# A change to a kernel

A Trainium2 kernel in Tile for eight cores. Each change is traced through the code before it is run; then its result is given, and at the end why.

## The inputs

From the reference program:

~~~python
kernel_name = 'mk_cond_resid_d4_seqx_r4_3834bb'
~~~

The reference program's inputs, by name, type and shape, before any split over the cores:

~~~text
x: bfloat16 [32, 256, 256]
cond_1024: bfloat16 [32, 256]
L0_cond_Wx: bfloat16 [256, 256]
L0_cond_Wh: bfloat16 [256, 256]
L1_cond_W: bfloat16 [256, 256]
L1_cond_V: bfloat16 [256, 256]
L1_cond_alpha: bfloat16 [256]
L2_cond_W_router: bfloat16 [8, 512]
L2_cond_router_bias: bfloat16 [8]
L2_cond_s_w1: bfloat16 [2, 512, 256]
L2_cond_s_w3: bfloat16 [2, 512, 256]
L2_cond_s_w2: bfloat16 [2, 256, 512]
L2_cond_r_w1: bfloat16 [8, 256, 256]
L2_cond_r_w2: bfloat16 [8, 256, 256]
L3_cond_conv_b: bfloat16 [256]
L3_cond_Wp: bfloat16 [256, 128]
L3_cond_bp: bfloat16 [128]
L3_cond_Ws: bfloat16 [256, 64]
L3_cond_bs: bfloat16 [64]
L3_cond_A_log: bfloat16 [64]
L3_cond_dt_log: bfloat16 [64]
L3_cond_Wo: bfloat16 [64, 256]
L3_cond_bo: bfloat16 [256]
~~~

## The kernel

This version passes the check below. Parts that the changes do not touch are left out, as marked.

~~~python
import math
import numpy as np
import concourse.bass as bass
from concourse import mybir
from concourse.masks import make_identity
BF = mybir.dt.bfloat16
F32 = mybir.dt.float32
U32 = mybir.dt.uint32
OP = mybir.AluOpType
ACT = mybir.ActivationFunctionType
PSUM = bass.MemoryType.PSUM
ET = mybir.EngineType
T = 256
NB = 4
GEN = 128
NC = 16
CL = T // NC
WARM = 8
NJ = CL + WARM + 1
CHUNKS = [24] + [32] * 6 + [24, 16]
PE_NS, DVE_NS, ACT_NS, POOL_NS = 420.0, 270.0, 480.0, 520.0
ALPHA_LO = float(np.float32(np.exp(-1.0 / 5.0)))
ALPHA_HI = float(np.float32(np.exp(-1.0 / 25.0)))
def input_shard_spec():
    return {"x": (("core_a", "core_b", "hbm"), None, None)}
def kernel(tc, ins, outs):
# ... lines 27 to 29 left out
    with (
        tc.tile_pool(name="const", bufs=1) as const,
        tc.tile_pool(name="stage", bufs=2) as stage,
        tc.tile_pool(name="work", bufs=3) as work,
        tc.tile_pool(name="psl1", bufs=1, space=PSUM) as psl1,
        tc.tile_pool(name="psw", bufs=5, space=PSUM) as psw,
        tc.tile_pool(name="psa", bufs=1, space=PSUM) as psa,
        tc.manual_schedule(engines={ET.PE, ET.DVE, ET.Activation, ET.Pool}),
    ):
        MM = nc.tensor.matmul
        def mm(o, l, r, start):
            MM(o, lhsT=l, rhs=r, start=start, stop=True, skip_group_check=True)
        warm = const.tile([1, 8], F32, name="warm")
        nc.gpsimd.memset(warm[:], 0.0)
        nc.scalar.activation(out=warm[:], in_=warm[:], func=ACT.Tanh)
        ident = const.tile([128, 128], BF, name="ident")
        make_identity(nc, ident[:])
        cpx = const.tile([128, 128], BF, name="ones")
        nc.vector.memset(cpx[:], 1.0)
        negone = const.tile([1, 128], BF, name="negone")
        nc.vector.memset(negone[:], -1.0)
        onerow = const.tile([1, 512], BF, name="onerow")
        nc.vector.memset(onerow[:], 1.0)
        def load_nat(eng, name, ap, shape):
            t = const.tile(shape, BF, name=name)
            eng.dma_start(out=t[:], in_=ap)
            return t
        Wx_n = load_nat(nc.sync, "Wx_n", ins["L0_cond_Wx"].rearrange("(k p) m -> p k m", p=128), [128, 2, 256])
        Wh_n = load_nat(nc.scalar, "Wh_n", ins["L0_cond_Wh"].rearrange("(k p) m -> p k m", p=128), [128, 2, 256])
        xtok = const.tile([128, 2, NB, 256], BF, name="xtok")
# ... lines 60 to 62 left out
        cown = const.tile([NB, 256], BF, name="cown")
# ... lines 64 to 66 left out
        alp = const.tile([128, 2], BF, name="alp")
        nc.scalar.dma_start(out=alp[:], in_=ins["L1_cond_alpha"].rearrange("(k p) -> p k", p=128))
        P = [psl1.tile([128, GEN // 2, 2, NB], F32, name=f"P{i}") for i in range(2)]
        def l1_init():
            for p in range(2):
                mm(P[p][:].rearrange("p a b c -> p (a b c)"), negone[:], onerow[:], True)
        l1_init()
        def tpose(srcs, dst, np_=128, nf=128):
            n = len(srcs)
            ps = psw.tile([128, 8, 128], BF, name="tp", tag="w")
            for i, s in enumerate(srcs):
                nc.tensor.transpose(ps[:nf, i, :np_], s, ident[:np_, :np_])
            h = n // 2
            nc.scalar.copy(out=dst[:, :h], in_=ps[:nf, :h, :np_])
            nc.vector.tensor_copy(out=dst[:, h:], in_=ps[:nf, h:n, :np_])
        WxT = const.tile([128, 2, 256], BF, name="WxT")
        WhT = const.tile([128, 2, 256], BF, name="WhT")
        WT = const.tile([128, 2, 256], BF, name="WT")
        xT = const.tile([128, 2, T + WARM, NB], BF, name="xT")
        nc.gpsimd.memset(xT[:, :, T:], 0.0)
        HH = const.tile([128, 2, NJ, NC, NB], BF, name="HH")
        nc.gpsimd.memset(HH[:, :, 0], 0.0)
        S = const.tile([128, 2, T + 1, NB], BF, name="S")
        def tr_sq(src, dst):
            tpose([src[:, m, k * 128:(k + 1) * 128] for k in range(2) for m in range(2)],
                  dst[:].rearrange("p k (m c) -> p (k m) c", m=2))
# ... lines 93 to 96 left out
        condT = const.tile([128, 2, NB], BF, name="condT")
# ... lines 98 to 105 left out
        a2 = const.tile([128, 2], F32, name="a2")
        nc.vector.tensor_scalar(out=a2[:], in0=alp[:], scalar1=ALPHA_LO, scalar2=ALPHA_HI, op0=OP.max, op1=OP.min)
        om = const.tile([128, 2], F32, name="om")
        nc.vector.tensor_scalar(out=om[:], in0=a2[:], scalar1=-1.0, scalar2=1.0, op0=OP.mult, op1=OP.add)
        c2 = const.tile([128, 2], F32, name="c2")
        nc.vector.reciprocal(out=c2[:], in_=om[:])
        nc.vector.tensor_tensor(out=c2[:], in0=c2[:], in1=a2[:], op=OP.mult)
        chi = const.tile([128, 2], BF, name="chi")
        nc.vector.tensor_copy(out=chi[:], in_=c2[:])
        nchi = const.tile([128, 2], F32, name="nchi")
        nc.vector.tensor_scalar(out=nchi[:], in0=chi[:], scalar1=-1.0, scalar2=None, op0=OP.mult)
        A = const.tile([128, 2, NB], F32, name="A")
        n0 = const.tile([128, 2, NB], F32, name="n0")
        offd = const.tile([128, 128], BF, name="offd")
        nc.vector.tensor_scalar(out=offd[:], in0=ident[:], scalar1=-1.0, scalar2=1.0, op0=OP.mult, op1=OP.add)
        for m in range(2):
# ... lines 122 to 125 left out
            nc.vector.tensor_tensor(out=blk, in0=blk, in1=offd[:], op=OP.mult)
            nc.vector.scalar_tensor_tensor(out=blk, in0=ident[:], scalar=nchi[:, m:m + 1], in1=blk, op0=OP.mult, op1=OP.add)
        class Op:
            __slots__ = ("eng", "cost", "fn", "deps", "step", "acq", "rel", "after")
            def __init__(self, eng, cost, fn, deps, acq, rel, after):
                self.eng, self.cost, self.fn = eng, cost, fn
                self.deps, self.acq, self.rel, self.after = deps, acq, rel, after
                self.step = None
        LAG = {"pe": 2, "dve": 2, "act": 1, "pool": 1}
        queue = []
        free = {"w": 3, "acc": 1}
        debt = {"pe": 0.0, "dve": 0.0, "act": 0.0, "pool": 0.0}
        def add(eng, cost, fn, deps=(), acq=None, rel=None, after=0, front=False):
            op = Op(eng, cost, fn, [d for d in deps if d is not None], acq, rel, after)
            queue.insert(0 if front else len(queue), op)
            return op
        def ready(op, step):
            if step < op.after:
                return False
            for d in op.deps:
                if d.step is None:
                    return False
                if d.eng == op.eng:
                    lag = 1 if op.eng == "dve" else 0
                else:
                    lag = LAG[op.eng]
                if step < d.step + lag:
                    return False
            return op.acq is None or free[op.acq] > 0
        def fill(step, budget):
            for e in debt:
                debt[e] = min(0.0, debt[e]) + budget[e]
            progress = True
            while progress:
                progress = False
                keep = []
                for op in queue:
                    if debt[op.eng] > 0 and ready(op, step):
                        if op.acq:
                            free[op.acq] -= 1
                        op.fn()
                        op.step = step
                        debt[op.eng] -= op.cost
                        if op.rel:
                            free[op.rel] += 1
                        progress = True
                    else:
                        keep.append(op)
                queue[:] = keep
        def hsl(t):
            if t < NJ - 1:
                return t, 0
            c = (t - WARM) // CL
            return t - CL * c, c
        def h_runs(t0, n):
            runs = []
            for t in range(t0, t0 + n):
                j, c = hsl(t)
                if runs and runs[-1][2] == c and runs[-1][1] + runs[-1][3] == j:
                    runs[-1][3] += 1
                else:
                    runs.append([t, j, c, 1])
            return runs
        def l0_step(j):
            ps = psw.tile([128, 2, NC, NB], F32, name="l0ps", tag="w")
            first = True
            for m in range(2):
                for k in range(2):
                    mm(ps[:, m], WxT[:, k, m * 128:(m + 1) * 128], xT[:, k, j:j + CL * (NC - 1) + 1:CL, :], first)
                    first = False
            for m in range(2):
                for k in range(2):
                    mm(ps[:, m], WhT[:, k, m * 128:(m + 1) * 128], HH[:, k, j], False)
            nc.scalar.activation(out=HH[:, :, j + 1], in_=ps[:], func=ACT.Tanh)
        nbuf = [n0]
        def l1_fill(t0, n, src):
            if src == "x":
                parts = [(t0, n)]
            else:
                parts = []
                t = t0
                while t < t0 + n:
                    e = min(t0 + n, NJ - 1) if t < NJ - 1 else min(t0 + n, ((t - WARM) // CL + 1) * CL + WARM)
                    while hsl(t)[0] == WARM and hsl(t)[1] and e + CL <= t0 + n:
                        e += CL
                    parts.append((t, e - t))
                    t = e
            for (ts, cnt) in parts:
                j, c = hsl(ts)
                for p in range(2):
                    i0 = ((ts % GEN) + p) // 2
                    for k in range(2):
                        if src == "x":
                            r = xT[:, k, ts + p:ts + cnt:2, :]
                        elif cnt > CL and ts >= NJ - 1:
                            r = HH[:, k, WARM + p:WARM + CL:2, c:c + cnt // CL, :].rearrange("p j c b -> p c j b")
                        else:
                            r = HH[:, k, j + p:j + cnt:2, c, :]
                        for m in range(2):
                            mm(P[p][:, i0:i0 + cnt // 2, m, :], WT[:, k, m * 128:(m + 1) * 128], r, False)
        def l1_step(t):
            Pt = P[t % 2][:, (t % GEN) // 2]
            for i in range(4):
                m, k = i // 2, i % 2
                mm(Pt[:, m], V_n[:, k, m * 128:(m + 1) * 128], S[:, k, t], False)
            no = nbuf[0]
            nc.vector.tensor_tensor(out=S[:, :, t + 1, :], in0=Pt, in1=no[:], op=OP.is_gt)
            if t + 1 < T:
                d = work.tile([128, 2, NB], F32, name="l1d")
                nc.vector.tensor_tensor(out=d[:], in0=no[:], in1=Pt, op=OP.subtract)
                nn = work.tile([128, 2, NB], F32, name="l1n")
                nc.vector.tensor_tensor(out=nn[:], in0=d[:], in1=A[:], op=OP.mult)
                nbuf[0] = nn
        w = {}
        deps = {}
        def q_tpose(srcs, dst, np_=128, nf=128, out_dt=BF):
            n = len(srcs)
            box = {}
            def first():
                box["ps"] = psw.tile([128, 8, 128], BF, name="tp", tag="w")
            op = None
            for i, s in enumerate(srcs):
                def go(i=i, s=s):
                    if i == 0:
                        first()
                    nc.tensor.transpose(box["ps"][:nf, i, :np_], s, ident[:np_, :np_])
                op = add("pe", 107, go, [op], acq="w" if i == 0 else None)
            h = n // 2
            e1 = add("act", 160 + 0.83 * h * np_, lambda: nc.scalar.copy(out=dst[:, :h], in_=box["ps"][:nf, :h, :np_]), [op])
            return add("dve", 66 + 1.04 * (n - h) * np_, lambda: nc.vector.tensor_copy(out=dst[:, h:], in_=box["ps"][:nf, h:n, :np_]), [op, e1], rel="w")
        def setup_dma():
            w["s1"] = load_nat(nc.sync, "s1", ins["L2_cond_s_w1"].rearrange("e (g p) d -> p (e g) d", p=128), [128, 8, 256])
            w["call"] = load_nat(nc.sync, "call", ins["cond_1024"][:, :], [32, 256])
            w["Wp"] = load_nat(nc.sync, "Wp", ins["L3_cond_Wp"].rearrange("(k p) n -> p k n", p=128), [128, 2, 128])
            w["s3"] = load_nat(nc.sync, "s3", ins["L2_cond_s_w3"].rearrange("e (g p) d -> p (e g) d", p=128), [128, 8, 256])
            w["wr"] = load_nat(nc.sync, "wr", ins["L2_cond_W_router"][:, :], [8, 512])
            w["cb"] = load_nat(nc.sync, "cb", ins["L3_cond_conv_b"].rearrange("(k p) -> p k", p=128), [128, 2])
            w["bp"] = load_nat(nc.sync, "bp", ins["L3_cond_bp"].rearrange("(p o) -> p o", o=1), [128, 1])
            w["r1"] = load_nat(nc.sync, "r1", ins["L2_cond_r_w1"].rearrange("e (g p) d -> p (e g) d", p=128), [128, 16, 256])
            rb = const.tile([128, 8], BF, name="rb")
            nc.sync.dma_start(out=rb[:], in_=ins["L2_cond_router_bias"].rearrange("(o e) -> o e", o=1).to_broadcast([128, 8]))
            w["rbn"] = rb
            io = nc.inline_tensor(np.broadcast_to(np.arange(8, dtype=np.float32), (128, 8)).copy())
            iota = const.tile([128, 8], F32, name="iota")
            nc.sync.dma_start(out=iota[:], in_=io[:])
            w["iota"] = iota
            Wo = const.tile([65, 256], BF, name="Wo")
            nc.sync.dma_start(out=Wo[0:64], in_=ins["L3_cond_Wo"][:, :])
            nc.sync.dma_start(out=Wo[64:65], in_=ins["L3_cond_bo"].rearrange("(o d) -> o d", o=1))
            w["Wo"] = Wo
            w["bs"] = load_nat(nc.sync, "bs", ins["L3_cond_bs"].rearrange("(p o) -> p o", o=1), [64, 1])
            w["al"] = load_nat(nc.sync, "al", ins["L3_cond_A_log"].rearrange("(p o) -> p o", o=1), [64, 1])
            w["dl"] = load_nat(nc.sync, "dl", ins["L3_cond_dt_log"].rearrange("(p o) -> p o", o=1), [64, 1])
            w["Ws"] = load_nat(nc.sync, "Ws", ins["L3_cond_Ws"].rearrange("(k p) n -> p k n", p=128), [128, 2, 64])
            w["s2"] = load_nat(nc.sync, "s2", ins["L2_cond_s_w2"].rearrange("e (g p) f -> p (e g) f", p=128), [128, 4, 512])
            w["r2"] = load_nat(nc.sync, "r2", ins["L2_cond_r_w2"].rearrange("e (g p) f -> p (e g) f", p=128), [128, 16, 256])
        def setup_l2():
            s1T = const.tile([128, 2, 8, 128], BF, name="s1T")
            s3T = const.tile([128, 2, 8, 128], BF, name="s3T")
            s2T = const.tile([128, 2, 4, 2, 128], BF, name="s2T")
            r1T = const.tile([128, 2, 16, 128], BF, name="r1T")
            r2T = const.tile([128, 8, 2, 2, 128], BF, name="r2T")
            wrT = const.tile([128, 4, 8], BF, name="wrT")
            w.update(s1T=s1T, s3T=s3T, s2T=s2T, r1T=r1T, r2T=r2T, wrT=wrT)
            def grp(src, dst, k, ng):
                o = None
                for g in range(0, ng, 4):
                    o = q_tpose([src[:, g + i, k * 128:(k + 1) * 128] for i in range(4)], dst[:, k, g:g + 4])
                return o
# ... lines 295 to 302 left out
            condR = const.tile([128, 2, 32, NB], BF, name="condR")
            rbf = const.tile([128, 8], F32, name="rbf")
            be = const.tile([128, 8], F32, name="be")
# ... lines 306 to 310 left out
        def setup_l3():
            cT = const.tile([128, 2, 32], F32, name="cT")
            M = const.tile([128, 32, 2, 128], BF, name="M")
            pb = const.tile([128, 1], F32, name="pb")
            dt = const.tile([64, 1], F32, name="dt")
            spA = const.tile([64, 1], F32, name="spA")
            dec = const.tile([64, 1], F32, name="dec")
            dbs = const.tile([64, 1], F32, name="dbs")
            decT = const.tile([64, NB, 32], F32, name="decT")
            decS = {n: const.tile([64, NB, n], F32, name=f"decT{n}") for n in sorted(set(CHUNKS)) if n != 32}
            x3f = const.tile([128, 2, (31 + T) * NB], BF, name="x3f")
            st0 = const.tile([64, NB, 1], F32, name="st0")
# ... lines 323 to 332 left out
            def pbm():
                box["ps"] = psw.tile([128, 512], F32, name="pbp", tag="w")
                for kt in range(2):
                    mm(box["ps"][:, 0:1], w["Wp"][:, kt], w["cb"][:, kt:kt + 1], kt == 0)
            o = add("pe", 60, pbm, acq="w", after=12)
            o1 = add("dve", 80, lambda: nc.vector.tensor_tensor(out=pb[:], in0=box["ps"][:, 0:1], in1=w["bp"][:], op=OP.add), [o], rel="w")
            def sp():
                nc.scalar.activation(out=dt[:], in_=w["dl"][:], func=ACT.Softplus)
                nc.scalar.activation(out=spA[:], in_=w["al"][:], func=ACT.Softplus)
            o2 = add("act", 2900, sp, after=NJ)
            def d1():
                nc.gpsimd.tensor_tensor(out=dec[:], in0=spA[:], in1=dt[:], op=OP.mult)
                nc.gpsimd.tensor_scalar(out=dec[:], in0=dec[:], scalar1=-1.0, scalar2=1.0, op0=OP.mult, op1=OP.add)
                nc.gpsimd.tensor_tensor(out=dbs[:], in0=dt[:], in1=w["bs"][:], op=OP.mult)
                nc.gpsimd.tensor_scalar(out=decT[:].rearrange("p b t -> p (b t)"), in0=cpx[:64, :128], scalar1=dec[:], scalar2=None, op0=OP.mult)
                nc.gpsimd.memset(decT[:, :, 0:1], 0.0)
                for n, d in decS.items():
                    nc.gpsimd.tensor_copy(out=d[:], in_=decT[:, :, 0:n])
            o3 = add("pool", 1500, d1, [o2])
            deps["l3c"] = [o1, o2, o3]
        l2_done = [None, None, None]
        l3_done = [None, None, None]
        def l2(t0, n, after):
            N = n * NB
# ... lines 357 to 359 left out
            x1 = work.tile([128, 2, n, NB], BF, name="x1")
            x2 = work.tile([128, 2, N], BF, name="x2")
# ... lines 362 to 370 left out
            def out_mm(m, lhs, rhs):
                if state["first"]:
                    box["acc"] = psa.tile([128, 2, N], F32, name="acc")
                mm(box["acc"][:, m], lhs, rhs, state["first"])
                state["first"] = False
            def up(wT, base, key, wd):
                prev = None
                for f in range(4):
                    for k in range(2):
                        def go(f=f, k=k):
                            if f == 0 and k == 0:
                                box[key] = psw.tile([128, 4, N], F32, name="hA", tag="w")
                            mm(box[key][:, f], wT[:, k, base + f], x2[:, k], f == 0 and k == 0)
                        prev = add("pe", c_w, go, ox + wd + [prev], acq="w" if f == 0 and k == 0 else None)
                return prev
            def rt():
                box["lg"] = psw.tile([128, 512], F32, name="lg", tag="w")
                for k in range(2):
                    mm(box["lg"][:N, 0:8], x2[:, k], w["wrT"][:, k], k == 0)
                for k in range(2):
                    mm(box["lg"][:N, 0:8], w["condR"][:, k, 0:n].rearrange("p t b -> p (t b)"), w["wrT"][:, 2 + k], False)
            olg = add("pe", 130, rt, ox + [deps["wr"], deps["rb"]], acq="w")
            sm8 = {}
            for nm in ("nx", "ex", "sg", "sel", "m8", "g0", "g1", "sm"):
                sm8[nm] = work.tile([128, 8], F32, name=nm)
            i8 = work.tile([128, 8], U32, name="i8")
            fi = work.tile([128, 2], F32, name="fi")
            one = {nm: work.tile([128, 1], F32, name=nm) for nm in ("den", "ok", "nok", "ri")}
            gt = work.tile([128, 8], BF, name="gt")
            gb = work.tile([128, 8, N], BF, name="gb")
            nx, ex, sg, sel, m8, g0, g1, sm = (sm8[k][:N] for k in ("nx", "ex", "sg", "sel", "m8", "g0", "g1", "sm"))
            den, ok, nok, ri = (one[k][:N] for k in ("den", "ok", "nok", "ri"))
            V = nc.vector
            r = add("dve", 80, lambda: V.tensor_scalar(out=nx, in0=box["lg"][:N, 0:8], scalar1=-1.0, scalar2=None, op0=OP.mult), [olg], rel="w")
            r = add("pool", 1600, lambda: nc.gpsimd.tensor_tensor(out=ex, in0=w["be"][:N], in1=nx, op=OP.pow), [r])
            r = add("dve", 80, lambda: V.tensor_scalar(out=ex, in0=ex, scalar1=1.0, scalar2=None, op0=OP.add), [r])
            r = add("dve", 80, lambda: V.reciprocal(out=sg, in_=ex), [r])
            r = add("dve", 80, lambda: V.tensor_tensor(out=sel, in0=sg, in1=w["rb"][:N], op=OP.add), [r])
# ... lines 409 to 421 left out
            th = [work.tile([128, 4, N], F32, name=f"th{e}") for e in range(2)]
            sl = [work.tile([128, 4, N], BF, name=f"sl{e}") for e in range(2)]
            pr = [work.tile([128, 4, N], BF, name=f"pr{e}") for e in range(2)]
            ge = [work.tile([128, 2, 2, N], BF, name=f"ge{e}") for e in range(4)]
            gg = [work.tile([128, 2, 2, N], BF, name=f"gg{e}") for e in range(4)]
            hb = [work.tile([128, 4, N], BF, name=f"hb{e}") for e in range(2)]
            opr = []
            for e in range(2):
                a = up(w["s1T"], e * 4, ("A", e), deps["s1"])
                a = add("act", 160 + 0.83 * 4 * N, lambda e=e: nc.scalar.activation(out=th[e][:], in_=box[("A", e)][:], func=ACT.Tanh, scale=0.5), [a])
                b = up(w["s3T"], e * 4, ("B", e), deps["s3"])
                last = None
                for f in range(4):
                    last = add("dve", 66 + 1.04 * N, lambda e=e, f=f: V.scalar_tensor_tensor(
                        out=sl[e][:, f], in0=th[e][:, f], scalar=1.0, in1=box[("A", e)][:, f], op0=OP.add, op1=OP.mult), [a], rel="w" if f == 3 else None)
                    if tail:
                        opr.append(add("dve", 66 + 1.04 * N, lambda e=e, f=f: V.scalar_tensor_tensor(
                            out=pr[e][:, f], in0=box[("B", e)][:, f], scalar=0.0625, in1=sl[e][:, f], op0=OP.mult, op1=OP.mult), [b, last], rel="w" if f == 3 else None))
                    else:
                        if f == 0:
                            b = add("act", 160 + 0.83 * 4 * N, lambda e=e: nc.scalar.mul(out=hb[e][:], in_=box[("B", e)][:], mul=0.0625), [b], rel="w")
                        opr.append(add("pool", 130 + 1.7 * N, lambda e=e, f=f: nc.gpsimd.tensor_tensor(
                            out=pr[e][:, f], in0=hb[e][:, f], in1=sl[e][:, f], op=OP.mult), [b, last]))
            oge = []
            for e in range(0, 8, 2):
                a = up(w["r1T"], e * 2, ("R", e), deps["r1"])
                oge.append(add("act", 160 + 0.83 * 4 * N, lambda e=e: nc.scalar.activation(
                    out=ge[e // 2][:].rearrange("p a b n -> p (a b) n"), in_=box[("R", e)][:], func=ACT.Gelu), [a], rel="w"))
            ogb = []
            for q in range(2):
                def bc(q=q):
                    box["gp", q] = psw.tile([128, 4, N], F32, name="gp", tag="w")
                    for e in range(4):
                        mm(box["gp", q][:, e], gt[:N, q * 4 + e:q * 4 + e + 1].to_broadcast([N, 128]), ident[:N, :N], e == 0)
                o = add("pe", 4 * c_w, bc, [ogt], acq="w")
                ogb.append(add("act", 160 + 0.83 * 4 * N, lambda q=q: nc.scalar.copy(out=gb[:, q * 4:q * 4 + 4], in_=box["gp", q][:]), [o], rel="w"))
            ogg = []
# ... lines 459 to 466 left out
            for k in range(2):
                prev = add("pe", c_w, lambda k=k: out_mm(k, ident[:], x2[:, k]), ox + [prev], acq="acc" if k == 0 else None)
            for e in range(2):
                for f in range(4):
                    for m in range(2):
                        prev = add("pe", c_w, lambda e=e, f=f, m=m: out_mm(m, w["s2T"][:, e, f, m], pr[e][:, f]), [opr[e * 4 + f], prev] + deps["s2"])
            for e in range(8):
                for f in range(2):
                    for m in range(2):
                        prev = add("pe", c_w, lambda e=e, f=f, m=m: out_mm(m, w["r2T"][:, e, f, m], gg[e // 2][:, e % 2, f]), [ogg[e], prev] + deps["r2"])
            c0 = (31 + t0) * NB
            l2_done.append(add("act", 160 + 0.83 * 2 * N, lambda: nc.scalar.copy(out=w["x3f"][:, :, c0:c0 + N], in_=box["acc"][:]), [prev], rel="acc"))
            return l2_done[-1]
        l3_prev = [None]
        def l3(t0, n, ox3):
            N = n * NB
            V = nc.vector
# ... lines 484 to 487 left out
            ct = work.tile([64, N], BF, name="ct")
            bt = work.tile([64, N], F32, name="bt")
            us = work.tile([64, N], F32, name="us")
            z = work.tile([64, NB, n], F32, name="z")
            st = work.tile([64, NB, n], F32, name="st", bufs=3)
            y = work.tile([65, n, NB], BF, name="y")
            mine = work.tile([128, 256], BF, name="mine")
            every = work.tile([128, 8, 256], BF, name="every")
            def upm():
                box["up"] = psw.tile([128, 512], F32, name="up", tag="w")
                for kt in range(2):
                    mm(box["up"][:64, :N], w["Ws"][:, kt], x3f[:, kt, c0:c0 + N], kt == 0)
            o = add("pe", 2 * c_w, upm, [ox3], acq="w")
            o3 = l3_done[-3]
            ou = add("act", 160 + 0.83 * N, lambda: nc.scalar.activation(
                out=us[:], in_=box["up"][:64, :N], func=ACT.Identity, bias=w["dbs"][:], scale=w["dt"][:]), [o, o3] + deps["l3c"], rel="w")
            prev = None
            for k in range(32):
                for kt in range(2):
                    def go(k=k, kt=kt):
                        if k == 0 and kt == 0:
                            box["pj"] = psw.tile([128, 512], F32, name="pj", tag="w")
                        mm(box["pj"][:, :N], w["M"][:, k, kt], x3f[:, kt, (t0 + k) * NB:(t0 + k) * NB + N], k == 0 and kt == 0)
                    prev = add("pe", c_w, go, [ox3 if k > 31 - n else l2_done[-2], prev] + deps["M"], acq="w" if k == 0 and kt == 0 else None)
            def acts():
                nc.scalar.activation(out=ct[:], in_=box["pj"][64:128, :N], func=ACT.Tanh, bias=w["pb"][64:128])
                nc.scalar.activation(out=bt[:], in_=box["pj"][0:64, :N], func=ACT.Softplus, bias=w["pb"][0:64])
            oa = add("act", 320 + 1.67 * N + 2600, acts, [prev, o3] + deps["l3c"], rel="w")
            oz = add("dve", 66 + 1.04 * N, lambda: V.tensor_tensor(
                out=z[:], in0=bt[:].rearrange("p (t b) -> p b t", b=NB), in1=us[:].rearrange("p (t b) -> p b t", b=NB), op=OP.mult), [oa, ou])
            pst = w["st"]
            oz = add("dve", 140, lambda: V.scalar_tensor_tensor(
# ... lines 520 to 525 left out
            om = add("pool", 100, lambda: nc.gpsimd.memset(y[64:65], 1.0), [prev])
            oy = add("dve", 66 + 1.04 * N, lambda: V.tensor_tensor(
                out=y[0:64], in0=st[:].rearrange("p b t -> p t b"), in1=ct[:].rearrange("p (t b) -> p t b", b=NB), op=OP.mult), [osc])
            def om1():
                box["op"] = psw.tile([128, 512], F32, name="op", tag="w")
                for kt in range(2):
                    mm(box["op"][:N, kt * 128:(kt + 1) * 128], x3f[:, kt, c0:c0 + N], ident[:], kt == 0)
            oo = add("pe", 2 * c_w, om1, [oa, oy], acq="w")
            oo = add("pe", 150, lambda: mm(box["op"][:N, 0:256], y[:].rearrange("p t b -> p (t b)"), w["Wo"][:], False), [oy, oo, om])
            oe = add("act", 160 + 213, lambda: nc.scalar.copy(out=mine[:N], in_=box["op"][:N, 0:256]), [oo], rel="w")
            def send():
                with tc.collective(replica_groups=[list(range(8))], shared_outs=[every[:N]], sems=1) as cc:
                    (recv,) = cc.sems
                    cc.remote_dma_broadcast_einops(every[:N], mine[:N], remote_sem=recv, repeat="R p f -> S p R f")
                    cc.wait_inc(recv, 16, acquire=[every[:N]])
                for rr in range(8):
                    nc.sync.dma_start(out=out[rr * NB:(rr + 1) * NB, t0:t0 + n, :].rearrange("b t d -> t b d"), in_=every[:N, rr])
# ... lines 543 to 547 left out
        t0 = 0
# ... lines 549 to 551 left out
        LEAD = 3
        fills = {t: 2 for t in range(0, NJ - 1, 2)}
        fills.update({NJ - 1: 40, 64: 64, 128: 64, 192: 64})
        xfills = {0: 8, 8: 56, 64: 64, 128: 64, 192: 64}
        ci = 0
        j = 0
        step = 0
        budget = dict(pe=PE_NS, dve=DVE_NS, act=ACT_NS, pool=POOL_NS)
        budget0 = dict(pe=270.0, dve=330.0, act=400.0, pool=POOL_NS)
        for t in range(-LEAD, T):
            if j < NJ - 1:
                l0_step(j)
                j += 1
                if j == NJ - 1:
                    free["w"] += 2
            if t >= 0:
                if t and t % GEN == 0:
                    l1_init()
                if t in xfills:
                    l1_fill(t, xfills[t], "x")
                if t in fills:
                    l1_fill(t, fills[t], "h")
                l1_step(t)
                while ci < len(bounds) and bounds[ci][0] + bounds[ci][1] <= t + 12:
# ... lines 576 to 579 left out
            fill(t, budget0 if j < NJ - 1 else budget)
        t = T
        big = dict(pe=700.0, dve=700.0, act=700.0, pool=700.0)
        while queue:
            fill(t, big)
            t += 1
            assert t < 3 * T, [(q.eng, q.cost, q.after, [d.step for d in q.deps], q.acq) for q in queue[:4]]
~~~

## The check

Each version is built for the chip and then run in the instruction-level simulator with its race detector on. The run must end, and the outputs must be finite and agree with the reference within bounds. A version can fail by a data race, a semaphore race, a deadlock, NaN or inf, wrong values, a read of memory that it has not written, or a refusal by the build. The simulator fills memory that was never written with NaN and refuses most reads of bytes that still belong to an earlier tile. Tile gives a tile its slot at its first write; tiles of one tag take their slots in the order in which the code first writes them, while other ready work may be reordered; a deadlock over slots is found when the kernel is built. The race detector takes semaphore waits and drains, with what follows from them, as order. Queue order serves between TensorE's matmuls and transposes, except in the row-tile case below; on another engine it does not order a compute instruction's write after an earlier compute instruction's read, whatever the distance. It also counts as data races, when nothing orders them, two engines on one PSUM bank and 32-partition quadrant, reads included; two matmuls from different row tiles of one tiling mode into one bank and quadrant; and two Pool instructions in which different Q7 cores both read or both write the same 16 partitions, the cores being counted from each operand's start partition. A wait on an engine's compute instruction covers its earlier compute instructions. Most reads of SBUF or PSUM bytes last written under another tensor's name are refused, padding included.

## Change 1, to the kernel above

~~~diff
--- before.py
+++ after.py
@@ -18,7 +18,6 @@
 WARM = 8
 NJ = CL + WARM + 1
 CHUNKS = [24] + [32] * 6 + [24, 16]
-PE_NS, DVE_NS, ACT_NS, POOL_NS = 420.0, 270.0, 480.0, 520.0
 ALPHA_LO = float(np.float32(np.exp(-1.0 / 5.0)))
 ALPHA_HI = float(np.float32(np.exp(-1.0 / 25.0)))
 def input_shard_spec():
@@ -32,7 +31,7 @@
         tc.tile_pool(name="stage", bufs=2) as stage,
         tc.tile_pool(name="work", bufs=3) as work,
         tc.tile_pool(name="psl1", bufs=1, space=PSUM) as psl1,
-        tc.tile_pool(name="psw", bufs=5, space=PSUM) as psw,
+        tc.tile_pool(name="psw", bufs=1, space=PSUM) as psw,
         tc.tile_pool(name="psa", bufs=1, space=PSUM) as psa,
         tc.manual_schedule(engines={ET.PE, ET.DVE, ET.Activation, ET.Pool}),
     ):
@@ -71,9 +70,17 @@
             for p in range(2):
                 mm(P[p][:].rearrange("p a b c -> p (a b c)"), negone[:], onerow[:], True)
         l1_init()
+        banks = [psw.tile([128, 512], F32, name=f"bank{i}") for i in range(5)]
+        bank_free = [0.0] * 5
+        def grab(until):
+            i = min(range(5), key=lambda q: bank_free[q])
+            bank_free[i] = until
+            return banks[i]
+        lead_n = [-1000.0]
         def tpose(srcs, dst, np_=128, nf=128):
             n = len(srcs)
-            ps = psw.tile([128, 8, 128], BF, name="tp", tag="w")
+            lead_n[0] += 1
+            ps = grab(lead_n[0])[:].bitcast(BF).rearrange("p (a n) -> p a n", n=128)
             for i, s in enumerate(srcs):
                 nc.tensor.transpose(ps[:nf, i, :np_], s, ident[:np_, :np_])
             h = n // 2
@@ -126,52 +133,70 @@
             nc.vector.tensor_tensor(out=blk, in0=blk, in1=offd[:], op=OP.mult)
             nc.vector.scalar_tensor_tensor(out=blk, in0=ident[:], scalar=nchi[:, m:m + 1], in1=blk, op0=OP.mult, op1=OP.add)
         class Op:
-            __slots__ = ("eng", "cost", "fn", "deps", "step", "acq", "rel", "after")
+            __slots__ = ("eng", "cost", "fn", "deps", "end", "acq", "rel", "after", "bank")
             def __init__(self, eng, cost, fn, deps, acq, rel, after):
                 self.eng, self.cost, self.fn = eng, cost, fn
                 self.deps, self.acq, self.rel, self.after = deps, acq, rel, after
-                self.step = None
-        LAG = {"pe": 2, "dve": 2, "act": 1, "pool": 1}
+                self.end = None
+                self.bank = None
+        LAT = {"pe": 250.0, "dve": 170.0, "act": 210.0, "pool": 210.0}
+        BUSY = 1e9
         queue = []
-        free = {"w": 3, "acc": 1}
-        debt = {"pe": 0.0, "dve": 0.0, "act": 0.0, "pool": 0.0}
-        def add(eng, cost, fn, deps=(), acq=None, rel=None, after=0, front=False):
+        clock = {"pe": 0.0, "dve": 0.0, "act": 0.0, "pool": 0.0}
+        acc_free = [0.0]
+        cur = [None]
+        def bank():
+            return banks[cur[0].bank]
+        def add(eng, cost, fn, deps=(), acq=None, rel=None, after=-1000, front=False):
             op = Op(eng, cost, fn, [d for d in deps if d is not None], acq, rel, after)
             queue.insert(0 if front else len(queue), op)
             return op
-        def ready(op, step):
+        def start_of(op, step):
             if step < op.after:
-                return False
+                return None
+            t = clock[op.eng]
             for d in op.deps:
-                if d.step is None:
-                    return False
-                if d.eng == op.eng:
-                    lag = 1 if op.eng == "dve" else 0
+                if d.end is None:
+                    return None
+                t = max(t, d.end + (LAT[d.eng] if d.eng != op.eng else (60.0 if op.eng != "pe" else 0.0)))
+            if op.acq == "w":
+                t = max(t, min(bank_free))
+            elif op.acq == "acc":
+                t = max(t, acc_free[0])
+            return t if t < BUSY else None
+        def issue(op, t):
+            queue.remove(op)
+            if op.acq == "w":
+                op.bank = min(range(5), key=lambda q: bank_free[q])
+                bank_free[op.bank] = BUSY
+            elif op.acq == "acc":
+                acc_free[0] = BUSY
+            cur[0] = op
+            op.fn()
+            op.end = t + op.cost
+            clock[op.eng] = op.end
+            if op.rel is not None:
+                if op.rel.acq == "w":
+                    bank_free[op.rel.bank] = op.end + LAT[op.eng]
                 else:
-                    lag = LAG[op.eng]
-                if step < d.step + lag:
-                    return False
-            return op.acq is None or free[op.acq] > 0
-        def fill(step, budget):
-            for e in debt:
-                debt[e] = min(0.0, debt[e]) + budget[e]
-            progress = True
-            while progress:
-                progress = False
-                keep = []
+                    acc_free[0] = op.end + LAT[op.eng]
+        def fill(step, limit):
+            while True:
+                best, bt = None, BUSY
+                seen = set()
                 for op in queue:
-                    if debt[op.eng] > 0 and ready(op, step):
-                        if op.acq:
-                            free[op.acq] -= 1
-                        op.fn()
-                        op.step = step
-                        debt[op.eng] -= op.cost
-                        if op.rel:
-                            free[op.rel] += 1
-                        progress = True
-                    else:
-                        keep.append(op)
-                queue[:] = keep
+                    if op.eng in seen:
+                        continue
+                    t = start_of(op, step)
+                    if t is None or t + (op.cost if op.eng in ("pe", "dve") else 0.0) > limit[op.eng]:
+                        continue
+                    if t < bt:
+                        best, bt = op, t
+                    if t <= clock[op.eng]:
+                        seen.add(op.eng)
+                if best is None:
+                    return
+                issue(best, bt)
         def hsl(t):
             if t < NJ - 1:
                 return t, 0
@@ -187,7 +212,7 @@
                     runs.append([t, j, c, 1])
             return runs
         def l0_step(j):
-            ps = psw.tile([128, 2, NC, NB], F32, name="l0ps", tag="w")
+            ps = grab(clock["pe"] + 900.0)[:, 0:2 * NC * NB].rearrange("p (m c b) -> p m c b", m=2, c=NC)
             first = True
             for m in range(2):
                 for k in range(2):
@@ -198,7 +223,7 @@
                     mm(ps[:, m], WhT[:, k, m * 128:(m + 1) * 128], HH[:, k, j], False)
             nc.scalar.activation(out=HH[:, :, j + 1], in_=ps[:], func=ACT.Tanh)
         nbuf = [n0]
-        def l1_fill(t0, n, src):
+        def l1_fill(t0, n, src, par=(0, 1)):
             if src == "x":
                 parts = [(t0, n)]
             else:
@@ -212,7 +237,7 @@
                     t = e
             for (ts, cnt) in parts:
                 j, c = hsl(ts)
-                for p in range(2):
+                for p in par:
                     i0 = ((ts % GEN) + p) // 2
                     for k in range(2):
                         if src == "x":
@@ -241,18 +266,17 @@
         def q_tpose(srcs, dst, np_=128, nf=128, out_dt=BF):
             n = len(srcs)
             box = {}
-            def first():
-                box["ps"] = psw.tile([128, 8, 128], BF, name="tp", tag="w")
-            op = None
+            op = acq = None
             for i, s in enumerate(srcs):
                 def go(i=i, s=s):
                     if i == 0:
-                        first()
+                        box["ps"] = bank()[:].bitcast(BF).rearrange("p (a n) -> p a n", n=128)
                     nc.tensor.transpose(box["ps"][:nf, i, :np_], s, ident[:np_, :np_])
-                op = add("pe", 107, go, [op], acq="w" if i == 0 else None)
+                op = add("pe", 80, go, [op], acq="w" if i == 0 else None)
+                acq = acq or op
             h = n // 2
             e1 = add("act", 160 + 0.83 * h * np_, lambda: nc.scalar.copy(out=dst[:, :h], in_=box["ps"][:nf, :h, :np_]), [op])
-            return add("dve", 66 + 1.04 * (n - h) * np_, lambda: nc.vector.tensor_copy(out=dst[:, h:], in_=box["ps"][:nf, h:n, :np_]), [op, e1], rel="w")
+            return add("dve", 66 + 1.04 * (n - h) * np_, lambda: nc.vector.tensor_copy(out=dst[:, h:], in_=box["ps"][:nf, h:n, :np_]), [op, e1], rel=acq)
         def setup_dma():
             w["s1"] = load_nat(nc.sync, "s1", ins["L2_cond_s_w1"].rearrange("e (g p) d -> p (e g) d", p=128), [128, 8, 256])
             w["call"] = load_nat(nc.sync, "call", ins["cond_1024"][:, :], [32, 256])
@@ -331,11 +355,11 @@
             deps["M"] = ms
             box = {}
             def pbm():
-                box["ps"] = psw.tile([128, 512], F32, name="pbp", tag="w")
+                box["ps"] = bank()
                 for kt in range(2):
                     mm(box["ps"][:, 0:1], w["Wp"][:, kt], w["cb"][:, kt:kt + 1], kt == 0)
             o = add("pe", 60, pbm, acq="w", after=12)
-            o1 = add("dve", 80, lambda: nc.vector.tensor_tensor(out=pb[:], in0=box["ps"][:, 0:1], in1=w["bp"][:], op=OP.add), [o], rel="w")
+            o1 = add("dve", 80, lambda: nc.vector.tensor_tensor(out=pb[:], in0=box["ps"][:, 0:1], in1=w["bp"][:], op=OP.add), [o], rel=o)
             def sp():
                 nc.scalar.activation(out=dt[:], in_=w["dl"][:], func=ACT.Softplus)
                 nc.scalar.activation(out=spA[:], in_=w["al"][:], func=ACT.Softplus)
@@ -374,17 +398,18 @@
                 mm(box["acc"][:, m], lhs, rhs, state["first"])
                 state["first"] = False
             def up(wT, base, key, wd):
-                prev = None
+                prev = acq = None
                 for f in range(4):
                     for k in range(2):
                         def go(f=f, k=k):
                             if f == 0 and k == 0:
-                                box[key] = psw.tile([128, 4, N], F32, name="hA", tag="w")
+                                box[key] = bank()[:, 0:4 * N].rearrange("p (a n) -> p a n", a=4)
                             mm(box[key][:, f], wT[:, k, base + f], x2[:, k], f == 0 and k == 0)
                         prev = add("pe", c_w, go, ox + wd + [prev], acq="w" if f == 0 and k == 0 else None)
-                return prev
+                        acq = acq or prev
+                return prev, acq
             def rt():
-                box["lg"] = psw.tile([128, 512], F32, name="lg", tag="w")
+                box["lg"] = bank()
                 for k in range(2):
                     mm(box["lg"][:N, 0:8], x2[:, k], w["wrT"][:, k], k == 0)
                 for k in range(2):
@@ -401,7 +426,7 @@
             nx, ex, sg, sel, m8, g0, g1, sm = (sm8[k][:N] for k in ("nx", "ex", "sg", "sel", "m8", "g0", "g1", "sm"))
             den, ok, nok, ri = (one[k][:N] for k in ("den", "ok", "nok", "ri"))
             V = nc.vector
-            r = add("dve", 80, lambda: V.tensor_scalar(out=nx, in0=box["lg"][:N, 0:8], scalar1=-1.0, scalar2=None, op0=OP.mult), [olg], rel="w")
+            r = add("dve", 80, lambda: V.tensor_scalar(out=nx, in0=box["lg"][:N, 0:8], scalar1=-1.0, scalar2=None, op0=OP.mult), [olg], rel=olg)
             r = add("pool", 1600, lambda: nc.gpsimd.tensor_tensor(out=ex, in0=w["be"][:N], in1=nx, op=OP.pow), [r])
             r = add("dve", 80, lambda: V.tensor_scalar(out=ex, in0=ex, scalar1=1.0, scalar2=None, op0=OP.add), [r])
             r = add("dve", 80, lambda: V.reciprocal(out=sg, in_=ex), [r])
@@ -427,34 +452,34 @@
             hb = [work.tile([128, 4, N], BF, name=f"hb{e}") for e in range(2)]
             opr = []
             for e in range(2):
-                a = up(w["s1T"], e * 4, ("A", e), deps["s1"])
+                a, qa = up(w["s1T"], e * 4, ("A", e), deps["s1"])
                 a = add("act", 160 + 0.83 * 4 * N, lambda e=e: nc.scalar.activation(out=th[e][:], in_=box[("A", e)][:], func=ACT.Tanh, scale=0.5), [a])
-                b = up(w["s3T"], e * 4, ("B", e), deps["s3"])
+                b, qb = up(w["s3T"], e * 4, ("B", e), deps["s3"])
                 last = None
                 for f in range(4):
                     last = add("dve", 66 + 1.04 * N, lambda e=e, f=f: V.scalar_tensor_tensor(
-                        out=sl[e][:, f], in0=th[e][:, f], scalar=1.0, in1=box[("A", e)][:, f], op0=OP.add, op1=OP.mult), [a], rel="w" if f == 3 else None)
+                        out=sl[e][:, f], in0=th[e][:, f], scalar=1.0, in1=box[("A", e)][:, f], op0=OP.add, op1=OP.mult), [a], rel=qa if f == 3 else None)
                     if tail:
                         opr.append(add("dve", 66 + 1.04 * N, lambda e=e, f=f: V.scalar_tensor_tensor(
-                            out=pr[e][:, f], in0=box[("B", e)][:, f], scalar=0.0625, in1=sl[e][:, f], op0=OP.mult, op1=OP.mult), [b, last], rel="w" if f == 3 else None))
+                            out=pr[e][:, f], in0=box[("B", e)][:, f], scalar=0.0625, in1=sl[e][:, f], op0=OP.mult, op1=OP.mult), [b, last], rel=qb if f == 3 else None))
                     else:
                         if f == 0:
-                            b = add("act", 160 + 0.83 * 4 * N, lambda e=e: nc.scalar.mul(out=hb[e][:], in_=box[("B", e)][:], mul=0.0625), [b], rel="w")
+                            b = add("act", 160 + 0.83 * 4 * N, lambda e=e: nc.scalar.mul(out=hb[e][:], in_=box[("B", e)][:], mul=0.0625), [b], rel=qb)
                         opr.append(add("pool", 130 + 1.7 * N, lambda e=e, f=f: nc.gpsimd.tensor_tensor(
                             out=pr[e][:, f], in0=hb[e][:, f], in1=sl[e][:, f], op=OP.mult), [b, last]))
             oge = []
             for e in range(0, 8, 2):
-                a = up(w["r1T"], e * 2, ("R", e), deps["r1"])
+                a, qa = up(w["r1T"], e * 2, ("R", e), deps["r1"])
                 oge.append(add("act", 160 + 0.83 * 4 * N, lambda e=e: nc.scalar.activation(
-                    out=ge[e // 2][:].rearrange("p a b n -> p (a b) n"), in_=box[("R", e)][:], func=ACT.Gelu), [a], rel="w"))
+                    out=ge[e // 2][:].rearrange("p a b n -> p (a b) n"), in_=box[("R", e)][:], func=ACT.Gelu), [a], rel=qa))
             ogb = []
             for q in range(2):
                 def bc(q=q):
-                    box["gp", q] = psw.tile([128, 4, N], F32, name="gp", tag="w")
+                    box["gp", q] = bank()[:, 0:4 * N].rearrange("p (a n) -> p a n", a=4)
                     for e in range(4):
                         mm(box["gp", q][:, e], gt[:N, q * 4 + e:q * 4 + e + 1].to_broadcast([N, 128]), ident[:N, :N], e == 0)
                 o = add("pe", 4 * c_w, bc, [ogt], acq="w")
-                ogb.append(add("act", 160 + 0.83 * 4 * N, lambda q=q: nc.scalar.copy(out=gb[:, q * 4:q * 4 + 4], in_=box["gp", q][:]), [o], rel="w"))
+                ogb.append(add("act", 160 + 0.83 * 4 * N, lambda q=q: nc.scalar.copy(out=gb[:, q * 4:q * 4 + 4], in_=box["gp", q][:]), [o], rel=o))
             ogg = []
             for e in range(8):
                 if tail and e % 2:
@@ -466,6 +491,8 @@
             prev = None
             for k in range(2):
                 prev = add("pe", c_w, lambda k=k: out_mm(k, ident[:], x2[:, k]), ox + [prev], acq="acc" if k == 0 else None)
+                if k == 0:
+                    qacc = prev
             for e in range(2):
                 for f in range(4):
                     for m in range(2):
@@ -475,7 +502,7 @@
                     for m in range(2):
                         prev = add("pe", c_w, lambda e=e, f=f, m=m: out_mm(m, w["r2T"][:, e, f, m], gg[e // 2][:, e % 2, f]), [ogg[e], prev] + deps["r2"])
             c0 = (31 + t0) * NB
-            l2_done.append(add("act", 160 + 0.83 * 2 * N, lambda: nc.scalar.copy(out=w["x3f"][:, :, c0:c0 + N], in_=box["acc"][:]), [prev], rel="acc"))
+            l2_done.append(add("act", 160 + 0.83 * 2 * N, lambda: nc.scalar.copy(out=w["x3f"][:, :, c0:c0 + N], in_=box["acc"][:]), [prev], rel=qacc))
             return l2_done[-1]
         l3_prev = [None]
         def l3(t0, n, ox3):
@@ -494,25 +521,27 @@
             mine = work.tile([128, 256], BF, name="mine")
             every = work.tile([128, 8, 256], BF, name="every")
             def upm():
-                box["up"] = psw.tile([128, 512], F32, name="up", tag="w")
+                box["up"] = bank()
                 for kt in range(2):
                     mm(box["up"][:64, :N], w["Ws"][:, kt], x3f[:, kt, c0:c0 + N], kt == 0)
             o = add("pe", 2 * c_w, upm, [ox3], acq="w")
             o3 = l3_done[-3]
             ou = add("act", 160 + 0.83 * N, lambda: nc.scalar.activation(
-                out=us[:], in_=box["up"][:64, :N], func=ACT.Identity, bias=w["dbs"][:], scale=w["dt"][:]), [o, o3] + deps["l3c"], rel="w")
+                out=us[:], in_=box["up"][:64, :N], func=ACT.Identity, bias=w["dbs"][:], scale=w["dt"][:]), [o, o3] + deps["l3c"], rel=o)
             prev = None
             for k in range(32):
                 for kt in range(2):
                     def go(k=k, kt=kt):
                         if k == 0 and kt == 0:
-                            box["pj"] = psw.tile([128, 512], F32, name="pj", tag="w")
+                            box["pj"] = bank()
                         mm(box["pj"][:, :N], w["M"][:, k, kt], x3f[:, kt, (t0 + k) * NB:(t0 + k) * NB + N], k == 0 and kt == 0)
                     prev = add("pe", c_w, go, [ox3 if k > 31 - n else l2_done[-2], prev] + deps["M"], acq="w" if k == 0 and kt == 0 else None)
+                    if k == 0 and kt == 0:
+                        qpj = prev
             def acts():
                 nc.scalar.activation(out=ct[:], in_=box["pj"][64:128, :N], func=ACT.Tanh, bias=w["pb"][64:128])
                 nc.scalar.activation(out=bt[:], in_=box["pj"][0:64, :N], func=ACT.Softplus, bias=w["pb"][0:64])
-            oa = add("act", 320 + 1.67 * N + 2600, acts, [prev, o3] + deps["l3c"], rel="w")
+            oa = add("act", 320 + 1.67 * N + 2600, acts, [prev, o3] + deps["l3c"], rel=qpj)
             oz = add("dve", 66 + 1.04 * N, lambda: V.tensor_tensor(
                 out=z[:], in0=bt[:].rearrange("p (t b) -> p b t", b=NB), in1=us[:].rearrange("p (t b) -> p b t", b=NB), op=OP.mult), [oa, ou])
             pst = w["st"]
@@ -527,12 +556,12 @@
             oy = add("dve", 66 + 1.04 * N, lambda: V.tensor_tensor(
                 out=y[0:64], in0=st[:].rearrange("p b t -> p t b"), in1=ct[:].rearrange("p (t b) -> p t b", b=NB), op=OP.mult), [osc])
             def om1():
-                box["op"] = psw.tile([128, 512], F32, name="op", tag="w")
+                box["op"] = bank()
                 for kt in range(2):
                     mm(box["op"][:N, kt * 128:(kt + 1) * 128], x3f[:, kt, c0:c0 + N], ident[:], kt == 0)
-            oo = add("pe", 2 * c_w, om1, [oa, oy], acq="w")
+            oo = qop = add("pe", 2 * c_w, om1, [oa, oy], acq="w")
             oo = add("pe", 150, lambda: mm(box["op"][:N, 0:256], y[:].rearrange("p t b -> p (t b)"), w["Wo"][:], False), [oy, oo, om])
-            oe = add("act", 160 + 213, lambda: nc.scalar.copy(out=mine[:N], in_=box["op"][:N, 0:256]), [oo], rel="w")
+            oe = add("act", 160 + 213, lambda: nc.scalar.copy(out=mine[:N], in_=box["op"][:N, 0:256]), [oo], rel=qop)
             def send():
                 with tc.collective(replica_groups=[list(range(8))], shared_outs=[every[:N]], sems=1) as cc:
                     (recv,) = cc.sems
@@ -550,37 +579,58 @@
             bounds.append((t0, n))
             t0 += n
         LEAD = 3
-        fills = {t: 2 for t in range(0, NJ - 1, 2)}
-        fills.update({NJ - 1: 40, 64: 64, 128: 64, 192: 64})
-        xfills = {0: 8, 8: 56, 64: 64, 128: 64, 192: 64}
+        STEP = 566.0
+        def block_fill(t0, n, src, deps_):
+            for p in (1, 0):
+                add("pe", 4 * (0.52 * max(2 * n, 52)), lambda p=p: l1_fill(t0, n, src, (p,)), deps_, front=True)
+        def reset(h):
+            for p in (1, 0):
+                ops.append(add("dve", 340, lambda p=p: nc.vector.memset(P[p][:, h * GEN // 4:(h + 1) * GEN // 4], -1.0), front=True))
         ci = 0
         j = 0
-        step = 0
-        budget = dict(pe=PE_NS, dve=DVE_NS, act=ACT_NS, pool=POOL_NS)
-        budget0 = dict(pe=270.0, dve=330.0, act=400.0, pool=POOL_NS)
+        C = 0.0
         for t in range(-LEAD, T):
             if j < NJ - 1:
                 l0_step(j)
+                clock["pe"] = max(clock["pe"], C) + 8 * 36.0
+                clock["act"] = max(clock["act"], clock["pe"] + 200.0) + 160.0
                 j += 1
-                if j == NJ - 1:
-                    free["w"] += 2
             if t >= 0:
-                if t and t % GEN == 0:
-                    l1_init()
-                if t in xfills:
-                    l1_fill(t, xfills[t], "x")
-                if t in fills:
-                    l1_fill(t, fills[t], "h")
+                if t == 0:
+                    l1_fill(0, 8, "x")
+                elif t == 2:
+                    block_fill(8, 16, "x", [])
+                elif t == 4:
+                    block_fill(24, 40, "x", [])
+                elif t == 8:
+                    block_fill(64, 64, "x", [])
+                if t < NJ - 1 and t % 2 == 0:
+                    l1_fill(t, 2, "h")
+                    clock["pe"] = max(clock["pe"], C) + 216.0
+                elif t == NJ - 1:
+                    l1_fill(t, 8, "h")
+                    clock["pe"] = max(clock["pe"], C) + 216.0
+                    block_fill(64, 64, "h", [])
+                    block_fill(32, 32, "h", [])
+                elif t == 66 or t == 130:
+                    h = (t // 64) - 1
+                    ops = []
+                    reset(h)
+                    block_fill(t - 2 + 64, 64, "h", ops)
+                    block_fill(t - 2 + 64, 64, "x", ops)
                 l1_step(t)
+                clock["pe"] = max(clock["pe"], C) + 81.0
+                clock["dve"] = max(clock["dve"], clock["pe"] + 257.0) + 77.0
+                C = clock["dve"] + 150.0
+                clock["dve"] += 160.0
                 while ci < len(bounds) and bounds[ci][0] + bounds[ci][1] <= t + 12:
                     c = bounds[ci]
                     ox3 = l2(c[0], c[1], c[0] + c[1] + 1)
                     l3(c[0], c[1], ox3)
                     ci += 1
-            fill(t, budget0 if j < NJ - 1 else budget)
-        t = T
-        big = dict(pe=700.0, dve=700.0, act=700.0, pool=700.0)
-        while queue:
-            fill(t, big)
-            t += 1
-            assert t < 3 * T, [(q.eng, q.cost, q.after, [d.step for d in q.deps], q.acq) for q in queue[:4]]
+            else:
+                C += 700.0
+            lim = C + (25.0 if t >= NJ else 120.0)
+            fill(t, {"pe": lim, "dve": lim + 330.0, "act": lim, "pool": lim})
+        fill(T + 1, {e: BUSY for e in clock})
+        assert not queue, [(q.eng, q.cost, q.after, [d.end for d in q.deps], q.acq) for q in queue[:4]]
~~~

### Trace

1. Hunks in order.
 - `PE_NS...` constants removed.
 - `psw` goes from bufs=5 to bufs=1.
 - Five fixed tiles `bank0..4`, plus `bank_free` and `grab`; `tpose` takes a bf16 view of one.
 - `Op` gets `end` and `bank`. `ready`/`fill` become `start_of`/`issue`/`fill` on a modelled clock, and the default `after` goes from 0 to -1000.
 - `l0_step` uses `grab`; `l1_fill` gets `par`.
 - `q_tpose`, `pbm`, `up`, `rt`, `bc`, `upm`, `pj` and `om1` use `bank()`; `rel` becomes the acquiring Op. `acc` is released by `qacc`.
 - Main loop: `block_fill`, `reset` (a VectorE memset on halves of `P[p]`), no second `l1_init`, new fill times, one unbounded last `fill`.

2. PSUM space. `bank{i}` is [128,512] F32, which is 2048 bytes per partition, one bank. Distinct names make five slots, as `P{i}` already makes two in a bufs=1 pool. `acc` is 2·128·4 = 1024 bytes, padded to one bank. 5+2+1 = 8. The printed lines leave no other `psw.tile`.

3. Views. `bitcast(BF)` of 512 fp32 gives 1024 bf16, rearranged to 8×128. l0 takes `0:128` as 2·16·4 = 128 columns. `4 * N` is at most 512. All fit one bank.

4. Written bits in reused banks. Can an old bit make a new group add to stale data? Each new use begins with a start=True matmul (`f == 0 and k == 0`, `kt == 0`, `first`, `e == 0`) or a transpose. The Trainium skill's PSUM page says such a matmul clears the bits of the whole bank in the quadrants it writes, and a 2-byte transpose clears as well. In `om1` the kt=1 columns then find clear bits and overwrite, and `Wo` adds. No stale addition arises.

5. Reuse of a bank. `issue` sets `bank_free[op.bank] = BUSY` and only the `rel` op resets it, after its `op.fn()` has been traced. An acquirer needs `t < BUSY`, so it is traced after the last read. The readers name the same tile, so Tile adds the waits. In `q_tpose` the ACT read precedes the VectorE one (`[op, e1]`), and the release comes with the latter.

6. `grab` does not test BUSY. Can an l0 step land on a held bank? The old code held two slots back for l0; that reserve is gone. Mostly transposes and `pbm` run before l0 ends: l2's first chunk is added at t=12 with `after` 25, though the first `pj` matmuls of the same chunk wait only for `deps["M"]`. A trip by hand with four-way transposes queued throughout (costs: PE 4·80, ACT 372, DVE 332; `setup_l2` and `setup_l3` partly left out):
 - t=-3: pe 288, lim 820. Six transposes: A whole, half of B. Two BUSY.
 - t=-2: pe 1056, lim 1520. B ends, C begins; ACT copies A from 1416 to 1788. Three BUSY.
 - t=-1: pe 1744, lim 2220. C ends, D whole. ACT takes B to 2476. DVE takes A at 1998, and 2330 ≤ 2550, so A is released. Three BUSY.
 - t=0: pe 2729, C=3213, lim 3333. E takes A's bank, F takes l0's bank (free at 3044): five BUSY. DVE then takes B at 3223, and 3555 ≤ 3663, so B is released. Four BUSY at the end.
 - t=1: l0 grabs B's bank, free at 4189. 4189+80 = 4269 > 4262, so none is acquired. DVE takes C: three BUSY.
 - t=2: G acquired, DVE takes D: three BUSY and two more free.

7. Does that hold in general? For t≥0 the DVE clock enters `fill` at C+10, its limit is C+450, and one 332 evacuation fits. ACT begins at least one copy a step, so an evacuation with a finished `e1` is waiting. It is earlier in the queue than later DVE work and wins ties through `seen`. The released bank is free only at C+342+170, beyond the PE limit C+120, so it is not retaken in the same fill. Each fill with a release therefore ends with at most four BUSY, and the next grab finds a finite one. Left-out DVE or ACT operations placed ahead of the evacuations could upset this; that part stays open.

8. `reset`. At t=66, h = 66//64-1 = 0: columns 0:32 of each `P[p]`, steps 0..63, last read by l1_step(63), already traced. At t=130, h=1: columns 32:64. VectorE writes fp32, legal in PSUM. Do later start=False matmuls add to -1? `l1_init` wrote all 512 columns on 128 partitions, so every bit is set; the PSUM page says VectorE writes leave bits alone, and no later start=True touches P. They add to -1.

9. Bank collision between that memset and l1 matmuls in the other half of the same bank? Both name tile `P[p]`, and Tile serializes two engines on one bank within a tensor. Ordered.

10. Are the fills traced before their use? Memset: C+10+340 = C+350 ≤ C+25+330 = C+355, a fit by 5; the second goes at t=67. The blocks depend on `ops`, and `add` copies a list holding both. A 64-step block half costs 4·0.52·128 = 266 against 484+25 = 509 of PE time, first in the queue, so four halves are done by about t=72, long before 128. The block at t=130 is likewise done before 192.

11. Early fills. x: 0..7 direct, 8..23 at t=2 (108 each), 24..63 at t=4, 64..127 at t=8. h: pairs to 23, 24..31 direct at t=24, 32..63 and 64..127 as blocks, with 32..63 in front (133 each against 604). By then j=23 was traced at t=20. Parts of (64,64): (64,8), (72,48), (120,8); the middle writes i0=36..59 from `HH[.., 8+p:24:2, 4:7]`, 24 entries. No hole and no double addition.

12. Termination. `after` of the last chunk is 256+1 = 257, and `fill(T + 1, ...)` passes `step < op.after`. With limits BUSY any ready op issues. Two early `pj` holders leave three banks for `up`; A is freed by its own ACT and DVE ops, and tail B follows A. No closed circle shows. Work tags with bufs=3 keep the `l3_done[-3]` guard on us, ct and bt; PE work per 32-step chunk is below its budget, so chunks should not drift three apart.

13. Names. `ops` is bound in the kernel before `reset` runs; `t0` in `block_fill` is its parameter; `cur[0].bank` is used only inside acquiring ops; `qpj`, `qop` and `qacc` are set before use.

14. Weighing. The riskiest new access is `l0_step` writing the bank from `grab`, which could strike a BUSY one and give wrong values. The line that closes it for the printed timing is the `rel=acq` evacuation that fits once in each fill. Next is the memset into `P`, closed by the bits that `l1_init` set. Forecast: it passes, with the unguarded `grab` the main doubt.

Verdict before the run: it passes the check (chance of passing: 74 in 100).

### Result

The version deadlocked.

~~~text
concourse.bass_interp.DeadlockException: Deadlock detected!
Tile y_3306 (needed by I-4524, InstMemset from kernel.py::555) is waiting for a slot of tag 'y' (without tag= or offset=, a tile's tag is its name) of pool 'work' (bufs=3); all of that tag's slots are held by y_1563, y_2164, y_2696.
If the tiles on a line above must be live at the same time, raise bufs= for their tag or give some of them another tag.
Core 0, ins I-4644, InstTensorTensor from kernel.py::489 deadlocked waiting for instruction I-4524, InstMemset from kernel.py::555 to start in instruction I-4644
Core 0, ins I-4659, InstTensorTensor from kernel.py::489 deadlocked waiting for instruction I-4644, InstTensorTensor from kernel.py::489 to start in instruction I-4659
Core 0, ins I-4660, InstMatmult from kernel.py::40 deadlocked waiting for instruction I-4644, InstTensorTensor from kernel.py::489 to complete in instruction I-4660
Core 0, ins I-4661, InstMatmult from kernel.py::40 deadlocked waiting for instruction I-4644, InstTensorTensor from kernel.py::489 to complete in instruction I-4661
Core 0, ins I-4661, InstMatmult from kernel.py::40 deadlocked waiting for instruction I-4660, InstMatmult from kernel.py::40 to start in instruction I-4661
Core 0, ins I-4662, InstMatmult from kernel.py::40 deadlocked waiting for instruction I-4661, InstMatmult from kernel.py::40 to start in instruction I-4662
Core 0, ins I-4664, InstMatmult from kernel.py::40 deadlocked waiting for instruction I-4663, InstMat
~~~

## Trying a fix

The top lines say that the memset I-4524 (`y[64:65]`, line 555) needs a fourth `y` slot. Pool queue order holds I-4644 behind it, a tensor_tensor at the left-out line 489, likely a `gg` product. TensorE's I-4660 and I-4661 wait for I-4644; the message is then cut. The oldest `y` is freed by its `Wo` matmul, which must stand behind those matmuls. `om` depends only on `prev`, likely the last `pj` matmul, while `acts` also carries `o3`. The change's `fill` admits a VectorE op only if its whole cost fits, so a dear left-out scan is likely put off while `pj` runs ahead. The memset must be traced after the `Wo` matmul three chunks back. What `l3_done` holds is left out, so a list of those matmuls is surer. `oy`, the other writer, has the same gap and follows `om`.

~~~diff
--- before.py
+++ after.py
@@ -506,4 +506,5 @@
             return l2_done[-1]
         l3_prev = [None]
+        y_done = [None, None, None]
         def l3(t0, n, ox3):
             N = n * NB
@@ -553,7 +554,7 @@
             l3_prev[0] = osc
             w["st"] = st[:, :, n - 1]
-            om = add("pool", 100, lambda: nc.gpsimd.memset(y[64:65], 1.0), [prev])
+            om = add("pool", 100, lambda: nc.gpsimd.memset(y[64:65], 1.0), [prev, y_done[-3]])
             oy = add("dve", 66 + 1.04 * N, lambda: V.tensor_tensor(
-                out=y[0:64], in0=st[:].rearrange("p b t -> p t b"), in1=ct[:].rearrange("p (t b) -> p t b", b=NB), op=OP.mult), [osc])
+                out=y[0:64], in0=st[:].rearrange("p b t -> p t b"), in1=ct[:].rearrange("p (t b) -> p t b", b=NB), op=OP.mult), [osc, om])
             def om1():
                 box["op"] = bank()
@@ -562,4 +563,5 @@
             oo = qop = add("pe", 2 * c_w, om1, [oa, oy], acq="w")
             oo = add("pe", 150, lambda: mm(box["op"][:N, 0:256], y[:].rearrange("p t b -> p (t b)"), w["Wo"][:], False), [oy, oo, om])
+            y_done.append(oo)
             oe = add("act", 160 + 213, lambda: nc.scalar.copy(out=mine[:N], in_=box["op"][:N, 0:256]), [oo], rel=qop)
             def send():
~~~

The fourth memset is now traced only after the `Wo` matmul that frees its slot, so neither Pool nor VectorE can stand ahead of that release. The new dependencies point only to earlier chunks or from `om` to `oy`, so they close no circle, and no space is added. A later tag such as `mine`, or the five banks held by early `up` and `pj` groups, could show a fault hidden so far. A pass is likelier than not. Chance of passing: 76 in 100.

The patched version passed the check.

The run confirms that tracing the memset after the `Wo` matmul three chunks back cures the fault for the check; the patched version was not run on a chip. No run tested the edge from `om` to `oy` alone. That `oy` "has the same gap" is not shown: `oa` lists `o3`, and `oy` follows `oa` through `oz` and likely `osc`, but what `l3_done` holds is left out. The late scan and the `gg` product were guesses at left-out lines.

## Why change 1 failed

Tile gives a tile its slot at its first write. A fourth first write of a tag with `bufs=3` must therefore not precede, in its engine's queue order, work without which none of the three earlier tiles can be released. The message and Tile's slot rule give this. The printed message is cut before it reaches the oldest `y`; that its release stands behind the waiting matmuls is inferred from the code, and the pass of the patched version agrees with it. The kernel that passed had the same unguarded memset; likely only its step and budget pacing kept the chunks close enough.

On a chip. The build stops while the instructions are being ordered, so no program exists and nothing reaches a chip.

The trace in hindsight. Step 12 went wrong: "Work tags with bufs=3 keep the `l3_done[-3]` guard on us, ct and bt; PE work per 32-step chunk is below its budget, so chunks should not drift three apart." The guard was checked for three tiles, and the other tags were left to an estimate of PE work. `y` is allocated beside them from the same pool, and its memset lists `[prev]` alone, in plain sight. Its release needs a long chain through `oa`, `oz`, `oy`, `om1` and the `Wo` matmul. A PE total says nothing of that chain, which crosses ACT and DVE.

"No closed circle shows" followed the bank acquirers; no step asked whether a Pool memset could block Pool work that the output matmuls need. The missing guard needed only the dependency list. The `grab` and `reset` doubts of steps 6 to 10 did not surface: the patched version keeps both and passes.

To carry over. When a change replaces the pacing of a hand-ordered schedule, check for each rotating tile that nothing which the release of the tile `bufs` uses earlier needs stands behind its first write in queue order. Making the first write depend on that release in the hand-made schedule is one way to ensure it. A first write on another engine, such as a constant-row memset, needs that check separately from its neighbours.
